# A change to a kernel

A Trainium2 kernel in raw Bass. Each change is traced through the code before it is run; then its result is given, and at the end why.

## The inputs

From the reference program:

~~~python
kernel_name = 'mk_prb_d2_jaxref_r8_3b395b'
~~~

The reference program's inputs, by name, type and shape:

~~~text
L0_attn_x: float32 [4, 512, 128]
L0_attn_w_qkv: float32 [128, 384]
L0_attn_w_out: float32 [128, 128]
L0_ffn_router_w: float32 [128, 8]
L0_ffn_router_b: float32 [8]
L0_ffn_we_gate: float32 [8, 128, 128]
L0_ffn_we_up: float32 [8, 128, 128]
L0_ffn_we_down: float32 [8, 128, 128]
L1_attn_Wq: float32 [128, 128]
L1_attn_bq: float32 [128]
L1_attn_Wk: float32 [128, 128]
L1_attn_bk: float32 [128]
L1_attn_Wv: float32 [128, 128]
L1_attn_bv: float32 [128]
L1_attn_Wo: float32 [128, 128]
L1_attn_bo: float32 [128]
L1_attn_Wks: float32 [128]
L1_attn_bks: float32 []
L1_ffn_w_gate: float32 [352, 128]
L1_ffn_w_up: float32 [352, 128]
L1_ffn_w_down: float32 [128, 352]
~~~

## The kernel

This version passes the check below. Parts that the changes do not touch are left out, as marked.

~~~python
from contextlib import ExitStack
import numpy as np
import concourse.bass as bass
from concourse import mybir
F32 = mybir.dt.float32
BF16 = mybir.dt.bfloat16
U32 = mybir.dt.uint32
ALU = mybir.AluOpType
ACT = mybir.ActivationFunctionType
AX = mybir.AxisListType
P = 128
C = 128
B = 4
T = 512
NB = T // P
H = 16
D = C // H
SCALE = float(1.0 / np.sqrt(D))
EXPERTS = 8
# ... lines 20 to 23 left out
FF = 352
FBLK = 16
# ... lines 26 to 53 left out
    at, cols, n = {}, [], 0
    for k, a in f.items():
        at[k] = (n, n + a.shape[1])
        n += a.shape[1]
        cols.append(a.astype(np.float32))
    return at, np.ascontiguousarray(np.concatenate(cols, axis=1))
MAX_TILES0 = [(qb, list(range(h, h + n))) for qb, n in ((3, 1), (2, 1), (1, 2), (0, 4)) for h in range(0, H, n)]
MAX_TILES1 = [(qb, list(range(h, h + n))) for qb, n in ((0, 8), (1, 4), (2, 4), (3, 4)) for h in range(0, H, n)]
# ... lines 62 to 65 left out
EXP_TILES1 = [(t, g) for t in range(NB) for g in ((0, 8) if t == 0 else (0, 8, None))]
RING = 4
# ... lines 68 to 84 left out
def schedule():
    order = []
    tiles0, tiles1 = iter(range(len(MAX_TILES0))), iter(range(len(MAX_TILES1)))
    def add(*names):
        order.extend((name, None) if isinstance(name, str) else name for name in names)
    def maxima0(count):
        for _ in range(count):
# ... lines 92 to 94 left out
        for _ in range(count):
# ... lines 96 to 112 left out
    for n, (t, g) in enumerate(EXP_TILES1):
# ... lines 114 to 119 left out
        if t and g == 8:
            add(("copy_out1", t - 1))
        if t and g is None:
            add(("turn_out1", t - 1), ("divide1", t - 1))
    add(("values1", NB - 1), ("copy_out1", NB - 1), "statisticsn")
    maxima0(MAX0_OUT[0])
    add(("turn_out1", NB - 1), ("divide1", NB - 1), "normalizen")
    maxima0(MAX0_OUT[1])
    add("out1", "xqT1", "att1")
    for t in range(NB):
        if t not in FFN_LATE:
            maxima0(MAX0_BY_FFN[t])
            add(("ffn_in1", t), ("ffn_mul1", t))
    maxima0(len(MAX_TILES0) - sum(name == "score0" for name, _ in order))
    add("negate0", ("ffn_in1", FFN_LATE[0]), "turn_maxima0", ("ffn_mul1", FFN_LATE[0]), "xTn", "inn",
        ("ffn_in1", FFN_LATE[1]), "splitn", ("ffn_mul1", FFN_LATE[1]), "routern")
    for s in range(16):
# ... lines 137 to 140 left out
        if kb == 0:
            if g:
                add(("copy_out0", g - 1))
            add(("quantize_h1", g))
        if kb == 1 and g:
            add(("ffn_turn1", g - 1))
        if kb == 2 and g:
            add(("turn_out0", g - 1), ("divide0", g - 1))
        if kb == 3 and g:
            add(("ffn_out1", g - 1))
        if kb in (1, 3):
            add(("weights0", s // 2))
# ... lines 153 to 158 stand in the diff
        def sb(name, shape, dt=F32):
            return ctx.enter_context(nc.sbuf_tensor(name, shape, dt))
        per_batch = {}
        def sig(name, raises):
            per_batch[name] = raises
            return ctx.enter_context(nc.semaphore(name))
        def at(signal, b, k):
            return b * per_batch[signal.name] + k
        scores = [ctx.enter_context(nc.psum_tensor(f"scores{n}", [P, 1024], F32)) for n in range(2)]
        o_ps = ctx.enter_context(nc.psum_tensor("o_ps", [P, 512], F32))
        gu_ps = ctx.enter_context(nc.psum_tensor("gu_ps", [P, 1024], F32))
        y_ps = ctx.enter_context(nc.psum_tensor("y_ps", [P, 512], F32))
        g_ps, u_ps = gu_ps[:, 0:512], gu_ps[:, 512:1024]
        score_banks = [tile[:, a:a + 512] for tile in scores for a in (0, 512)]
        def max_bank(n):
            if n < BESIDE:
                return score_banks[2 + n % 2]
# ... lines 176 to 182 stand in the diff
        constb = sb("constb", [P, NBF], BF16)
        def cf(name):
            a, b = CAT[name]
            return const[:, a - NBF:b - NBF]
        def cb(name):
            a, b = CAT[name]
            return constb[:, a:b]
        wqkv = sb("wqkv", [P, 3 * C])
        wout0 = sb("wout0", [P, C])
        wrouter = sb("wrouter", [P, EXPERTS])
        brouter = sb("brouter", [P, EXPERTS])
        wgu = sb("wgu", [P, EXPERTS, 2 * C])
        wdown0 = sb("wdown0", [P, EXPERTS, C])
        wq1 = sb("wq1", [P, C])
        wk1 = sb("wk1", [P, C])
        wv1 = sb("wv1", [P, C])
        wo1 = sb("wo1", [P, C])
        bq1 = sb("bq1", [P, 1])
        bk1 = sb("bk1", [P, 1])
        bv1 = sb("bv1", [P, C])
        bo1 = sb("bo1", [P, C])
# ... lines 204 to 206 left out
        wgate1 = sb("wgate1", [P, FF])
        wup1 = sb("wup1", [P, FF])
        wdown1 = sb("wdown1", [P, 3, C])
        xs = sb("xs", [P, NB, C])
# ... lines 211 to 214 left out
        xn = [sb(f"xn{n}", [P, NB, C]) for n in range(2)]
# ... lines 216 to 225 left out
        probs = [sb(f"probs{n}", [P, 1024]) for n in range(RING)]
# ... lines 227 to 242 left out
        sg = sb("sg", [P, NB, C])
        hb = [sb(f"hb{n}", [P, NB, C]) for n in range(2)]
        hT = sb("hT", [P, T])
        x1 = sb("x1", [P, NB, C])
        x1b = sb("x1b", [P, NB, C])
# ... lines 248 to 263 left out
        hf = sb("hf", [P, NB, FF])
        hqT = [sb(f"hqT{n}", [P, 3, P]) for n in range(2)]
        tie = mask_kq
        qval, qmag = qf, srow
        xqT, sgf = onT, sg[:, :, :].rearrange("p t c -> p (t c)")[:, 0:FF]
        flat = hf[:, :, :].rearrange("p t f -> p (t f)")
# ... lines 270 to 281 stand in the diff
        setup_step = sig("setup_step", 0)
        table_ready = sig("table_ready", 0)
        wf_ready = sig("wf_ready", 0)
        wT_psum = sig("wT_psum", 0)
# ... lines 286 to 291 left out
        xn_ready = pair("xn_ready", 1)
# ... lines 293 to 315 left out
        o_normed = pair("o_normed", 4)
        onT_psum = pair("onT_psum", 1)
        onT_ready = pair("onT_ready", 1)
        att_psum = pair("att_psum", 1)
        router_psum = sig("router_psum", 1)
        logits_ready = sig("logits_ready", 1)
# ... lines 322 to 332 left out
        x1b_ready = sig("x1b_ready", 1)
# ... lines 334 to 343 left out
        vg_psum = sig("vg_psum", 1)
        vgath_ready = sig("vgath_ready", 1)
        maskA_psum = sig("maskA_psum", 1)
        maskA_ready = sig("maskA_ready", 1)
# ... lines 348 to 354 stand in the diff
        ff_psum = sig("ff_psum", NB)
        ff_silu = sig("ff_silu", NB)
        hf_ready = sig("hf_ready", NB)
        hq_ready = sig("hq_ready", NB)
# ... lines 359 to 361 left out
        result_ready = sig("result_ready", 1)
        stored = sig("stored", 16)
        def blk(t):
            return slice(P * t, P * t + P)
# ... lines 366 to 380 stand in the diff
            def load_x(b):
                sp.dma_start(xs[:, :, :], ins["L0_attn_x"][bass.ds(b, 1)].rearrange("a (n p) c -> p (a n) c", p=P)
# ... lines 383 to 395 stand in the diff
                load(dst[:, :], ins[f"L1_attn_{name}"].rearrange("(c a) -> c a", a=1))
            for dst, name in ((bv1, "bv"), (bo1, "bo")):
                load(dst[:, :], ins[f"L1_attn_{name}"].partition_broadcast(P))
            load(bks[:, :], ins["L1_attn_bks"].partition_broadcast(P))
            assert load.n == N_WEIGHTS, load.n
            for w, name in enumerate(("L1_ffn_w_gate", "L1_ffn_w_up")):
                sp.dma_start(wfn[:, 3 * w * P:(3 * w + 2) * P].rearrange("p (a k) -> p a k", a=2),
                             ins[name][0:2 * P, :].rearrange("(a p) k -> p a k", p=P)).then_inc(ffn_loaded, 16)
                sp.dma_start(wfn[0:96, (3 * w + 2) * P:(3 * w + 3) * P], ins[name][2 * P:FF, :]).then_inc(ffn_loaded, 16)
            sp.dma_start(wfn[:, 6 * P:6 * P + FF], ins["L1_ffn_w_down"]).then_inc(ffn_loaded, 16)
            def bounce(b, l):
                sp.wait_ge(q_split[l], at(q_split[l], b, 1))
                sp.dma_start(dq[l].rearrange("s c t -> c s t"), qparts[l][:, :, :]).then_inc(bounced[l], 16)
                sp.wait_ge(k_split[l], at(k_split[l], b, 1))
                sp.dma_start(dk[l].rearrange("s c t -> c s t"), kparts[l][:, :, :]).then_inc(bounced[l], 16)
            def stack(b, l):
                sp.wait_ge(bounced[l], at(bounced[l], b, 32))
                for n, (pq, pk) in enumerate(TERMS):
                    rows = slice(D * n, D * n + D)
                    sp.dma_start(qs[l][rows, :, :], dq[l][pq].rearrange("(h d) t -> d h t", d=D)).then_inc(stacked[l], 16)
                    sp.dma_start(ks[l][rows, :, :], dk[l][pk].rearrange("(h d) t -> d h t", d=D)).then_inc(stacked[l], 16)
            def stack_maxima(b, l):
                sp.wait_ge(neg_copied[l], at(neg_copied[l], b, 1))
                for a in range(SPLITS):
                    sp.dma_start(qs[l][KROWS + a:KROWS + a + 1, :, :],
                                 negT[l][H * a:H * a + H, :]).then_inc(neg_stacked[l], 16)
            def turn(i, j, n):
                if j is not None:
                    bounce(j, 1)
                    stack(j, 1)
                if n is not None:
                    sp.wait_ge(moe_added, at(moe_added, i, 1))
                    load_x(n)
                if j is not None:
                    stack_maxima(j, 1)
                if i is not None:
                    stack_maxima(i, 0)
                if n is not None:
                    bounce(n, 0)
                    sp.wait_ge(exp_psum[0], at(exp_psum[0], i, EXPS0))
                    stack(n, 0)
            bounce(0, 0)
            sp.wait_ge(rows_set, ROWS_SET[0])
            stack(0, 0)
            turn(0, None, 1)
            sp.wait_ge(rows_set, ROWS_SET[1])
# ... lines 442 to 446 left out
        def _(pe):
            s0, s1 = scores
            def transposes(dst, src, ident, mark):
                for n, s in enumerate(src):
                    last = nc.tensor.transpose(dst[n], s, ident)
                last.then_inc(mark, 1)
            def to_feature_major(b, l, bank):
                pe.wait_ge(xn_ready[l], at(xn_ready[l], b, 1))
                transposes([bank[:, blk(t)] for t in range(NB)], [xn[l][:, t, :] for t in range(NB)],
                           cf("ident32"), xnT_psum[l])
            def negated_maxima(b, l):
# ... lines 458 to 460 left out
                transposes([ob[0:SPLITS * H, blk(t)] for t in range(NB)],
                           [negparts[l][:, t].rearrange("p s h -> p (s h)") for t in range(NB)],
                           cb("ident"), neg_psum[l])
            def turn_out(b, l, n):
                pe.wait_ge(o_copied[l], at(o_copied[l], b, n + 1))
                if n:
                    pe.wait_ge(o_normed[l], at(o_normed[l], b, n))
                transposes([g_ps[:, blk(t)] for t in range(NB)], [oraw[n % 2][:, blk(t)] for t in range(NB)],
                           cf("ident32"), oT_psum[l])
            def project_out(b, l, w):
                pe.wait_ge(o_normed[l], at(o_normed[l], b, 4))
                transposes([u_ps[:, blk(t)] for t in range(NB)], [on[:, t, :] for t in range(NB)],
                           cf("ident32"), onT_psum[l])
                pe.wait_ge(onT_ready[l], at(onT_ready[l], b, 1))
                for t in range(NB):
                    last = nc.tensor.matmul(y_ps[:, blk(t)], onT[:, blk(t)], w[:, :], start=True, stop=True)
                last.then_inc(att_psum[l], 1)
            def project_in0(b, j):
                pe.wait_ge(xnT_ready[0], at(xnT_ready[0], b, 1))
# ... lines 480 to 486 stand in the diff
                last.then_inc(router_psum, 1)
            def values_in0(b, previous):
                if previous is None:
                    pe.wait_ge(q_split[0], at(q_split[0], b, 1))
                else:
                    pe.wait_ge(exp_done[0], at(exp_done[0], previous, EXPS0))
                for t in range(NB):
                    last = nc.tensor.matmul(s0[:, blk(t)], xnT[:, blk(t)], wqkv[:, 2 * C:], start=True, stop=True)
                last.then_inc(v_psum[0], 1)
            def expert_in(b, previous, e, half):
                if e:
                    pe.wait_ge(h_ready, at(h_ready, b, 2 * e - 1 + half))
                elif previous is not None:
                    if half == 0:
                        pe.wait_ge(o_normed[0], at(o_normed[0], previous, 4))
                    else:
                        pe.wait_ge(onT_ready[0], at(onT_ready[0], previous, 1))
                for t in (2 * half, 2 * half + 1):
                    last = nc.tensor.matmul(gu_ps[:, 256 * t:256 * t + 256], xnT[:, blk(t)], wgu[:, e, :],
                                            start=True, stop=True)
                last.then_inc(gu_psum, 1)
            def expert_turn(b, e):
# ... lines 509 to 511 left out
                transposes([o_ps[:, blk(t)] for t in range(NB)], [hb[e % 2][:, t, :] for t in range(NB)],
                           cf("ident32"), hT_psum)
            def expert_out(b, previous, e):
                pe.wait_ge(hT_ready, at(hT_ready, b, e + 1))
                if e == 0 and previous is not None:
                    pe.wait_ge(x1_ready, at(x1_ready, previous, 1))
                elif e == 0:
                    pe.wait_ge(logits_ready, at(logits_ready, b, 1))
# ... lines 520 to 547 left out
            def exp_tiles0(b, following, s):
                kb = STEPS0[s][1]
                for n, (u, heads) in enumerate(EXP_TILES0):
                    if u != s:
                        continue
                    if n == 0:
                        pe.wait_ge(neg_stacked[0], at(neg_stacked[0], b, 48))
                        pe.wait_ge(max_done[0], at(max_done[0], b, MAXIMA0))
                        if following is not None:
                            pe.wait_ge(k_split[0], at(k_split[0], following, 1))
# ... lines 558 to 589 left out
            def values_in1(b):
# ... lines 591 to 677 left out
            def exp_tile1(b, n):
# ... lines 679 to 685 left out
                for bank in range(2):
# ... lines 687 to 689 left out
                    for k in range(4):
                        if h0 is not None:
                            h = h0 + 4 * bank + k
                            last = nc.tensor.matmul(part[:, k, :], ks[1][0:MROWS, h, EXT * t:EXT * t + P],
                                                    qs[1][0:MROWS, h, blk(t)], start=False, stop=(k == 3))
                            continue
                        for half in range(2):
                            h = 2 * (4 * bank + k) + half
                            last = nc.tensor.matmul(part[TOPK * half:TOPK * half + TOPK, k, :],
                                                    ks[1][0:MROWS, h, EXT * t - TOPK:EXT * t],
                                                    qs[1][0:MROWS, h, blk(t)], start=False, stop=(k == 3),
                                                    tile_position=(0, TOPK * half))
                last.then_inc(exp_psum[1], 1)
            def values1(b, t):
                tiles = [n for n, (u, _) in enumerate(EXP_TILES1) if u == t]
# ... lines 705 to 710 left out
                for g in range(4):
                    for k in range(4):
                        h = 4 * g + k
                        last = nc.tensor.matmul(o_ps[32 * k:32 * k + VW, blk(g)], vaug[1][:, t, h, :],
                                                probs[tiles[h // 8] % RING][:, P * (h % 8):P * (h % 8) + P],
                                                start=True, stop=True, tile_position=(0, 32 * k))
                    for k in ((0, 2) if t else ()):
                        h = 4 * g + k
                        last = nc.tensor.matmul(o_ps[32 * k:32 * k + 2 * GW, blk(g)],
                                                vgath[:, t - 1, h:h + 2, :].rearrange("p h v -> p (h v)"),
# ... lines 721 to 751 stand in the diff
                last.then_inc(ffn_out_done, 1)
# ... lines 753 to 758 stand in the diff
                    pe.wait_ge(hqT_ready, at(hqT_ready, j, NB))
                    pe.wait_ge(result_ready, at(result_ready, j, 1))
                elif following is not None:
                    pe.wait_ge(logits_ready, at(logits_ready, following, 1))
                project_out(b, 0, wout0)
            def enter(b, i, j):
                if i is not None:
                    pe.wait_ge(max_done[0], at(max_done[0], i, MAXIMA0))
                to_feature_major(b, 0, s1[:, 512:1024])
            def turn_weights(w):
# ... lines 769 to 771 left out
                for n in range(3):
                    rows, cols = (96 if n == 2 and w < 2 else P), (96 if n == 2 and w == 2 else P)
                    last = nc.tensor.transpose(u_ps[0:cols, P * n:P * n + rows],
                                               wfn[0:rows, (3 * w + n) * P:(3 * w + n) * P + cols],
                                               cf("ident32")[0:rows, 0:rows])
                last.then_inc(wT_psum, 1)
            def turn(i, j, following):
                first = j is None
                previous = j
                for name, b, k in active(i, j, following):
# ... lines 782 to 809 left out
                    elif name == "xT1":
# ... lines 811 to 813 left out
                    elif name == "turn_scores1":
                        key_score_columns(b)
                    elif name == "ranks1":
                        ranks(b)
                    elif name == "gather1":
                        gather(b)
                    elif name == "keys_in1":
                        project_gathered(b)
                    elif name == "gathered_in1":
                        gathered_in(b)
                    elif name == "ranks_qk1":
                        slot_ranks(b)
                    elif name == "ranks_kq1":
                        slot_ranks_turned(b)
                    elif name == "values_in1":
                        values_in1(b)
                    elif name == "score1":
                        max_tile1(b, i, k)
                    elif name == "turn_maxima1":
                        negated_maxima(b, 1)
                    elif name == "exp1":
                        exp_tile1(b, k)
                    elif name == "values1":
                        values1(b, k)
                    elif name == "turn_out1":
                        turn_out(b, 1, k)
# ... lines 840 to 860 stand in the diff
            turn(B - 1, B - 2, None)
            turn(None, B - 1, None)
        @block.vector
        def _(dve):
            setup_steps = [0]
            def setup(ins):
# ... lines 867 to 880 stand in the diff
                link(nc.vector.reciprocal(qrec[0:rows, 0:groups], qscale[0:rows, 0:groups]))
                link(nc.vector.tensor_scalar(qrec[0:rows, 0:groups], qrec[0:rows, 0:groups], 1.0 - 2.0 ** -22, None, ALU.mult))
                link(nc.vector.tensor_tensor(g3(v), g3(src), each(qrec), ALU.mult))
                link(nc.vector.tensor_scalar(m.bitcast(U32), v.bitcast(U32), 0x7F800000, None, ALU.bitwise_and))
                link(nc.vector.tensor_scalar(m, m, 1.0, 1.5 * 2.0 ** 22, ALU.max, ALU.mult))
                link(nc.vector.tensor_tensor(v, v, m, ALU.add))
                link(nc.vector.tensor_tensor(v, v, m, ALU.subtract))
                return nc.vector.tensor_tensor(g3(dst), g3(v), each(qscale), ALU.mult)
            steps = [0, 0, 0]
            def step(b, l, ins):
                steps[l] += 1
                ins.then_inc(vec_step[l], 1)
                dve.wait_ge(vec_step[l], at(vec_step[l], b, steps[l]))
            ENTRY = (2, 1)
            def statistics(b, l, src):
                if l == 0:
                    dve.wait_ge(x_loaded, at(x_loaded, b, 16))
                for t in range(NB):
                    last = nc.vector.bn_stats(stats[l][:, t, :], src[:, t, :])
                step(b, ENTRY[l], last)
# ... lines 901 to 903 left out
                step(b, ENTRY[l], last)
                nc.vector.tensor_scalar(var[l][:, :], mv[l][:, :, 1], EPS, None, ALU.add).then_inc(var_ready[l], 1)
            def normalize_tokens(b, l, src):
                dve.wait_ge(rstd_ready[l], at(rstd_ready[l], b, 1))
                for t in range(NB):
                    last = nc.vector.tensor_scalar(xn[l][:, t, :], src[:, t, :], mv[l][:, t, 0:1], rstd[l][:, t:t + 1],
                                                   ALU.subtract, ALU.mult)
                last.then_inc(xn_ready[l], 1)
# ... lines 912 to 928 left out
            def divide_by_sums(b, l, n):
# ... lines 930 to 933 left out
                dst = (on[:, :, 32 * n:32 * n + 32].rearrange("p t (k d) -> p t k d", d=D) if l == 0
                       else on[:, n, :].rearrange("p (a k d) -> p a k d", a=4, d=D))
                nc.vector.tensor_tensor(dst, o4[:, :, :, 0:D], s3.unsqueeze(3).broadcast_to([P, 4, 4, D]),
                                        ALU.mult).then_inc(o_normed[l], 1)
                dve.wait_ge(o_normed[l], at(o_normed[l], b, n + 1))
            def router_best(b):
                dve.wait_ge(router_psum, at(router_psum, b, 1))
                nc.vector.tensor_tensor(
                    logits[:, :, :], y_ps[:, 0:NB * EXPERTS].rearrange("p (t e) -> p t e", t=NB),
                    brouter[:, :].unsqueeze(1).broadcast_to([P, NB, EXPERTS]), ALU.add).then_inc(logits_ready, 1)
                dve.wait_ge(logits_ready, at(logits_ready, b, 1))
# ... lines 945 to 976 left out
            def maxima0(b, n):
# ... lines 978 to 981 left out
                src = bank[:, 0:k * (qb + 1) * P].rearrange("p (h k) -> p h k", h=k)
# ... lines 983 to 989 left out
                step(b, 1, nc.vector.scalar_tensor_tensor(tie[:, t, :], srow[:, blk(t)], scol[:, t:t + 1], cf("before"),
                                                          ALU.is_equal, ALU.mult))
# ... lines 992 to 1027 left out
            def masks(b):
                dve.wait_ge(maskA_psum, at(maskA_psum, b, 1))
                nc.vector.tensor_scalar(mask_qk[:, 0:P + EXT], scores[0][:, 0:P + EXT], TOPK - 0.5, MASKED,
                                        ALU.is_gt, ALU.mult)
                nc.vector.tensor_scalar(mask_qk[:, P + EXT:SLOTS], scores[0][:, 512:512 + 2 * EXT], TOPK - 0.5, MASKED,
                                        ALU.is_gt, ALU.mult).then_inc(maskA_ready, 1)
            def masks_turned(b):
                dve.wait_ge(maskB_psum, at(maskB_psum, b, 1))
                nc.vector.tensor_scalar(mask_kq[:, :, :], scores[0][:, 0:T].rearrange("p (t q) -> p t q", t=NB),
                                        TOPK - 0.5, MASKED, ALU.is_gt, ALU.mult)
                nc.vector.tensor_scalar(
                    mask_gq[:, :, :], scores[0][:, 512:896].rearrange("p (t q) -> p t q", t=NB - 1),
                    cf("slot_limit"), MASKED, ALU.is_gt, ALU.mult).then_inc(maskB_ready, 1)
            def maxima1(b, n):
                t, heads = MAX_TILES1[n]
                dve.wait_ge(max_psum[1], at(max_psum[1], b, n + 1))
                k, width = len(heads), P if t == 0 else EXT
                src = scores[n % 2][:, :].rearrange("p (a w) -> p a w", a=2)[:, :, 0:k // 2 * width]
# ... lines 1046 to 1063 stand in the diff
                dve.wait_ge(k_rounded[0], at(k_rounded[0], b, 1))
                split(b, 0, kparts[0], scores[0][:, 512:1024], rest, k_split[0])
            def quantize_weights(k):
# ... lines 1067 to 1073 stand in the diff
                else:
                    setup(ins)
            def copy_weights(w):
                dve.wait_ge(wT_psum, w + 1)
                if w < 2:
                    nc.vector.tensor_copy((wgate1, wup1)[w][:, :], u_ps[:, 0:FF]).then_inc(wT_copied, 1)
                else:
                    nc.vector.tensor_copy(wdown1[:, 0:2, :], u_ps[:, 0:256].rearrange("p (n c) -> p n c", n=2))
                    nc.vector.tensor_copy(wdown1[0:96, 2, :], u_ps[0:96, 256:384]).then_inc(wT_copied, 1)
            def turn(i, j, following):
                first = j is None
                steps[:] = [0, 0, 0]
                for name, b, k in active(i, j, following):
                    if name == "expert_mul0":
                        expert_product(b, *k)
                    elif name == "moe0":
                        dve.wait_ge(expert_done, at(expert_done, b, EXPERTS))
                        if j is not None:
                            dve.wait_ge(x1b_ready, at(x1b_ready, j, 1))
                        nc.vector.tensor_tensor(x1[:, :, :], y3, xs[:, :, :], ALU.add).then_inc(moe_added, 1)
# ... lines 1094 to 1106 left out
                    elif name == "att0":
                        dve.wait_ge(att_psum[0], at(att_psum[0], b, 1))
                        dve.wait_ge(moe_added, at(moe_added, b, 1))
                        nc.vector.tensor_tensor(x1[:, :, :], y3, x1[:, :, :], ALU.add).then_inc(x1_ready, 1)
# ... lines 1111 to 1113 left out
                    elif name == "normalizen":
                        normalize_tokens(b, 0, xs)
# ... lines 1116 to 1120 left out
                    elif name == "statistics1":
                        statistics(b, 1, x1)
                    elif name == "normalize1":
                        normalize_tokens(b, 1, x1)
                    elif name == "values_in1":
                        values_own(b)
                    elif name == "ahead1":
                        keys_ahead(b, k)
                    elif name == "picks1":
                        picks(b)
                    elif name == "split_q1":
                        dve.wait_ge(q_rounded[1], at(q_rounded[1], b, 1))
                        split(b, 1, qparts[1], qf[:, :], qf[:, :], q_split[1])
                    elif name == "split_k1":
                        dve.wait_ge(k_rounded[1], at(k_rounded[1], b, 1))
                        split(b, 1, kparts[1], kf, kf, k_split[1])
                    elif name == "gathered1":
                        gathered_ahead(b)
                        values_gathered(b)
                    elif name == "masks_qk1":
                        masks(b)
                    elif name == "masks_kq1":
                        masks_turned(b)
                    elif name == "max1":
                        maxima1(b, k)
# ... lines 1146 to 1182 stand in the diff
            turn(None, B - 1, None)
        @block.scalar
        def _(act):
            def copy(dst, src, mark):
                nc.scalar.activation(dst, src, ACT.Copy).then_inc(mark, 1)
# ... lines 1188 to 1190 left out
            def copy_heads(b, l):
                act.wait_ge(onT_psum[l], at(onT_psum[l], b, 1))
                copy(onT[:, :], u_ps, onT_ready[l])
# ... lines 1194 to 1198 left out
            def expert_silu(b, e, half):
                act.wait_ge(gu_psum, at(gu_psum, b, 2 * e + half + 1))
                two = slice(2 * half, 2 * half + 2)
                nc.scalar.activation(sg[:, two, :], gu_ps[:, :].rearrange("p (t w) -> p t w", t=NB)[:, two, 0:C],
# ... lines 1203 to 1208 left out
            def exponentials0(b, n):
                s, heads = EXP_TILES0[n]
                act.wait_ge(exp_psum[0], at(exp_psum[0], b, n + 1))
                if n >= 2 * RING:
                    act.wait_ge(pv_done[0], at(pv_done[0], b, EXP_TILES0[n - 2 * RING][0] + 1))
# ... lines 1214 to 1241 left out
            def exponentials1(b, n):
                act.wait_ge(exp_psum[1], at(exp_psum[1], b, n + 1))
                if n >= RING:
                    act.wait_ge(pv_done[1], at(pv_done[1], b, EXP_TILES1[n - RING][0] + 1))
                nc.scalar.activation(probs[n % RING][:, :], scores[n % 2][:, :], ACT.Exp, scale=SCALE
                                     ).then_inc(exp_done[1], 1)
            def ffn_silu(b, t):
                act.wait_ge(ff_psum, at(ff_psum, b, t + 1))
                if t:
                    act.wait_ge(hf_ready, at(hf_ready, b, t))
                nc.scalar.activation(sgf, g_ps[:, 0:FF], ACT.Silu).then_inc(ff_silu, 1)
# ... lines 1253 to 1268 left out
            def turn(i, j, following):
                for name, b, k in active(i, j, following):
# ... lines 1271 to 1278 left out
                    elif name == "exp0":
                        for n, (s, _) in enumerate(EXP_TILES0):
# ... lines 1281 to 1290 left out
                    elif name == "xT1":
# ... lines 1292 to 1295 left out
                    elif name == "gather1":
                        copy_gathered(b)
                    elif name == "keys_in1":
                        round_keys(b)
                    elif name == "gathered_in1":
                        gathered_scores(b)
                    elif name == "turn_maxima1":
                        copy_maxima(b, 1)
                    elif name == "exp1":
                        exponentials1(b, k)
                    elif name == "out1":
                        copy_heads(b, 1)
                    elif name == "xqT1":
                        act.wait_ge(xqT_psum, at(xqT_psum, b, 1))
                        copy(xqT[:, :], g_ps, xqT_ready)
                    elif name == "ffn_in1":
# ... lines 1312 to 1318 stand in the diff
            act.wait_ge(first_loaded, 16 * N_FIRST)
            feature_major0(0)
# ... lines 1321 to 1328 stand in the diff
            turn(None, B - 1, None)
            act.wait_ge(stored, 16 * B)
        @block.gpsimd
        def _(pool):
            sets = []
            for l in range(2):
                for rows in (slice(32, 64), slice(64, KROWS)):
                    sets += [(qs[l][rows, :, :].bitcast(F32), 0.0), (ks[l][rows, :, :].bitcast(F32), 0.0)]
                sets += [(ks[l][KROWS:MROWS, :, :], 1.0), (vaug[l][:, :, :, D + 1:], 0.0), (vaug[l][:, :, :, D:D + 1], 1.0)]
            for half in range(2):
                r = slice(TOPK * half, TOPK * half + TOPK)
# ... lines 1340 to 1346 stand in the diff
            for k, (dst, value) in enumerate(sets):
                nc.gpsimd.memset(dst, value).then_inc(rows_set, 1)
                pool.wait_ge(rows_set, k + 1)
            def deviation(b, l):
                pool.wait_ge(var_ready[l], at(var_ready[l], b, 1))
                nc.gpsimd.tensor_tensor(rstd[l][:, :], var[l][:, :], cf("minus_half"), ALU.pow).then_inc(rstd_ready[l], 1)
            def turn(i, j, following):
                for name, b, k in active(i, j, following):
                    if name == "statistics1":
                        deviation(b, 1)
                        pool.wait_ge(x1_ready, at(x1_ready, b, 1))
                        nc.gpsimd.tensor_tensor(x1b[:, :, :], x1[:, :, :], bo1[:, :].unsqueeze(1).broadcast_to([P, NB, C]),
                                                ALU.add).then_inc(x1b_ready, 1)
                    elif name == "statisticsn":
                        deviation(b, 0)
                    elif name == "exp1" and k < 2:
                        pool.wait_ge(exp_done[1], at(exp_done[1], b, k + 1))
                        p3 = probs[k][:, :].rearrange("p (h q) -> p h q", q=P)
                        nc.gpsimd.tensor_tensor(p3, p3, cf("times").unsqueeze(1).broadcast_to([P, 8, P]),
                                                ALU.mult).then_inc(times_done, 1)
# ... lines 1367 to 1372 stand in the diff
            turn(None, B - 1, None)
_TURNED = ("L1_attn_Wq", "L1_attn_Wk", "L1_attn_Wv", "L1_attn_Wo")
def kernel(**inputs):
    import concourse.bacc as _bacc
# ... lines 1377 to 1381 left out
    inputs["constants"] = shape_constants()[1]
# ... lines 1383 to 1391 left out
    out = nc.dram_tensor("out_0", (B, T, C), F32, kind="ExternalOutput").ap()
# ... lines 1393 to 1395 left out
~~~

## The check

Each version is built for the chip and then run in the instruction-level simulator with its race detector on. The run must end, and the outputs must be finite and agree with the reference within bounds. A version can fail by a data race, a semaphore race, a deadlock, NaN or inf, wrong values, a read of memory that it has not written, or a refusal by the build. The simulator fills memory that was never written with NaN and refuses most reads of bytes that still belong to an earlier tile.

## Change 1, to the kernel above

~~~diff
--- before.py
+++ after.py
@@ -153,6 +153,32 @@
     add(("ffn_turn1", NB - 1), ("values0", 15), ("copy_out0", 3), ("ffn_out1", NB - 1), "result1",
         ("turn_out0", 3), ("divide0", 3), "valuesn", "out0", "att0")
     return order
+def last_schedule():
+    order = []
+    def add(*names):
+        order.extend((name, None) if isinstance(name, str) else name for name in names)
+    add("statistics1", "normalize1", "xT1", "in1", "quantize1", "values_in1", "turn_scores1", "xqT1", ("ahead1", 0),
+        ("ahead1", 1), ("ffn_in1", 0), ("ahead1", 2), ("ahead1", 3), "ranks1", ("ffn_mul1", 0), ("ffn_in1", 1), "picks1",
+        "gather1", "split_q1", ("ffn_mul1", 1), "keys_in1", ("ffn_in1", 2), "split_k1", "gathered_in1",
+        ("ffn_mul1", 2), "gathered1", ("ffn_in1", 3), "ranks_qk1", "masks_qk1", "ranks_kq1", ("ffn_mul1", 3),
+        "masks_kq1", ("quantize_h1", 0), ("ffn_turn1", 0), ("ffn_out1", 0))
+    for n in range(len(MAX_TILES1)):
+        add(("score1", n), ("max1", n))
+    add("negate1", "turn_maxima1", ("quantize_h1", 1), ("ffn_turn1", 1), ("ffn_out1", 1), ("quantize_h1", 2))
+    for n, (t, g) in enumerate(EXP_TILES1):
+        add(("exp1", n))
+        if n == 0:
+            add(("ffn_turn1", 2), ("ffn_out1", 2), ("quantize_h1", 3))
+        if n == 4:
+            add(("ffn_turn1", 3), ("ffn_out1", 3), "result1")
+        if t and g == 0:
+            add(("values1", t - 1))
+        if t and g == 8:
+            add(("copy_out1", t - 1))
+        if t and g is None:
+            add(("turn_out1", t - 1), ("divide1", t - 1))
+    add(("values1", NB - 1), ("copy_out1", NB - 1), ("turn_out1", NB - 1), ("divide1", NB - 1), "out1", "att1")
+    return order
 def build(nc, ins, out, debug=None):
     CAT, _ = shape_constants()
     with ExitStack() as ctx:
@@ -176,7 +202,7 @@
             if n < EARLY:
                 return (u_ps, y_ps[:, :])[(n - BESIDE) % 2]
             return score_banks[(n - EARLY) % 4]
-        ORDER = schedule()
+        ORDER, LAST_ORDER = schedule(), last_schedule()
         NCONST = max(b for _, b in CAT.values())
         NBF = CAT["slot"][1]
         const = sb("const", [P, NCONST - NBF])
@@ -270,12 +296,17 @@
         kf = flat[:, 0:SLOTS]
         pick = flat[:, SLOTS:SLOTS + (NB - 1) ** 2 * TOPK].rearrange("p (j r) -> p j r", j=NB - 1)
         wfn = flat
+        hf_last = wgu[:, :, :].rearrange("p e f -> p (e f)")[:, 0:NB * FF].rearrange("p (t f) -> p t f", t=NB)
+        hb_flat = [h[:, :, :].rearrange("p t c -> p (t c)") for h in hb]
+        ffn_rooms = {False: (xn[1], hf, (qval, qmag)), True: (xs, hf_last, hb_flat)}
         dq = [nc.dram_tensor(f"dq{n}", [SPLITS, C, T], BF16).ap() for n in range(2)]
         dk = [nc.dram_tensor(f"dk{n}", [SPLITS, C, KEYS[n]], BF16).ap() for n in range(2)]
         def pair(name, raises, raises1=None):
             return [sig(name + "0", raises), sig(name + "1", raises if raises1 is None else raises1)]
         table_loaded = sig("table_loaded", 0)
+        btable_loaded = sig("btable_loaded", 0)
         first_loaded = sig("first_loaded", 0)
+        experts_loaded = sig("experts_loaded", 0)
         weights_loaded = sig("weights_loaded", 0)
         ffn_loaded = sig("ffn_loaded", 0)
         rows_set = sig("rows_set", 0)
@@ -348,7 +379,7 @@
         maskB_psum = sig("maskB_psum", 1)
         maskB_ready = sig("maskB_ready", 1)
         times_done = sig("times_done", 2)
-        att1_added = sig("att1_added", 1)
+        y1_added = sig("y1_added", 1)
         xq_ready = sig("xq_ready", 1)
         xqT_psum = sig("xqT_psum", 1)
         xqT_ready = sig("xqT_ready", 1)
@@ -366,15 +397,14 @@
         def half_probs(n):
             n %= 2 * RING
             return probs[n // 2][:, 512 * (n % 2):512 * (n % 2) + 512]
-        N_FIRST, N_WEIGHTS, N_FFN = 3, 14, 5
+        N_FIRST, N_EXPERTS, N_WEIGHTS, N_FFN = 3, 4, 10, 5
         block = ctx.enter_context(nc.Block())
         def active(i, j, n):
             batch = {"0": i, "1": j, "n": n}
-            return [(name, batch[name[-1]], k) for name, k in ORDER if batch[name[-1]] is not None]
+            return [(name, batch[name[-1]], k) for name, k in (LAST_ORDER if i is None else ORDER)
+                    if batch[name[-1]] is not None]
         @block.sync
         def _(sp):
-            sp.dma_start(probs[RING - 1][:, 0:NBF], ins["constants"][:, 0:NBF]).then_inc(table_loaded, 16)
-            sp.dma_start(const[:, :], ins["constants"][:, NBF:]).then_inc(table_loaded, 16)
             def load(dst, src):
                 sp.dma_start(dst, src).then_inc(weights_loaded, 16)
                 load.n += 1
@@ -383,13 +413,15 @@
                              ).then_inc(x_loaded, 16)
             load.n = 0
             load_x(0)
+            sp.dma_start(const[:, :], ins["constants"][:, NBF:]).then_inc(table_loaded, 16)
             for dst, src in ((wqkv[:, :], ins["L0_attn_w_qkv"]), (wrouter[:, :], ins["L0_ffn_router_w"]),
                              (brouter[:, :], ins["L0_ffn_router_b"].partition_broadcast(P))):
                 sp.dma_start(dst, src).then_inc(first_loaded, 16)
+            sp.dma_start(probs[RING - 1][:, 0:NBF], ins["constants"][:, 0:NBF]).then_inc(btable_loaded, 16)
             for e, name in enumerate(("L0_ffn_we_gate", "L0_ffn_we_up")):
-                load(wgu[:, :, e * C:(e + 1) * C], ins[name].rearrange("e c f -> c e f"))
-            load(wdown0[:, :, :], ins["L0_ffn_we_down"].rearrange("e f c -> f e c"))
-            load(wout0[:, :], ins["L0_attn_w_out"])
+                sp.dma_start(wgu[:, :, e * C:(e + 1) * C], ins[name].rearrange("e c f -> c e f")).then_inc(experts_loaded, 16)
+            sp.dma_start(wdown0[:, :, :], ins["L0_ffn_we_down"].rearrange("e f c -> f e c")).then_inc(experts_loaded, 16)
+            sp.dma_start(wout0[:, :], ins["L0_attn_w_out"]).then_inc(experts_loaded, 16)
             for dst, name in ((wq1, "Wq"), (wk1, "Wk"), (wv1, "Wv"), (wo1, "Wo")):
                 load(dst[:, :], ins[f"L1_attn_{name}"])
             for dst, name in ((bq1, "bq"), (bk1, "bk"), (wks_col, "Wks")):
@@ -480,7 +512,7 @@
                 nc.tensor.matmul(s0[:, 0:512], wqkv[:, 0:C], xnT[:, :], start=True, stop=True).then_inc(q_psum[0], 1)
                 nc.tensor.matmul(s0[:, 512:1024], wqkv[:, C:2 * C], xnT[:, :], start=True, stop=True).then_inc(k_psum[0], 1)
                 if j is not None:
-                    pe.wait_ge(att1_added, at(att1_added, j, 1))
+                    pe.wait_ge(y1_added, at(y1_added, j, 1))
                 for t in range(NB):
                     last = nc.tensor.matmul(y_ps[:, t * EXPERTS:(t + 1) * EXPERTS], xnT[:, blk(t)], wrouter[:, :],
                                             start=True, stop=True)
@@ -721,31 +753,37 @@
                                                 probs[tiles[2] % RING][:, P * (h // 2):P * (h // 2) + P],
                                                 start=False, stop=True, tile_position=(0, 32 * k), skip_group_check=True)
                 last.then_inc(pv_done[1], 1)
-            def ffn_turn_in(b):
+            def ffn_turn_in(b, last_turn):
                 pe.wait_ge(xq_ready, at(xq_ready, b, 1))
-                pe.wait_ge(o_normed[1], at(o_normed[1], b, 4))
-                transposes([g_ps[:, blk(t)] for t in range(NB)], [xn[1][:, t, :] for t in range(NB)], cf("ident32"), xqT_psum)
-            def ffn_in(b, t):
+                if not last_turn:
+                    pe.wait_ge(o_normed[1], at(o_normed[1], b, 4))
+                xq = ffn_rooms[last_turn][0]
+                transposes([g_ps[:, blk(t)] for t in range(NB)], [xq[:, t, :] for t in range(NB)], cf("ident32"), xqT_psum)
+            def ffn_in(b, last_turn, t):
                 if t == 0:
                     pe.wait_ge(xqT_ready, at(xqT_ready, b, 1))
-                    pe.wait_ge(onT_ready[1], at(onT_ready[1], b, 1))
+                    if not last_turn:
+                        pe.wait_ge(onT_ready[1], at(onT_ready[1], b, 1))
                 else:
                     pe.wait_ge(hf_ready, at(hf_ready, b, t))
                 nc.tensor.matmul(g_ps[:, 0:FF], xqT[:, blk(t)], wgate1[:, :], start=True, stop=True)
                 nc.tensor.matmul(u_ps[:, 0:FF], xqT[:, blk(t)], wup1[:, :], start=True, stop=True).then_inc(ff_psum, 1)
-            def ffn_turn(b, t):
+            def ffn_turn(b, last_turn, t):
                 pe.wait_ge(hq_ready, at(hq_ready, b, t + 1))
                 if t:
                     pe.wait_ge(hqT_ready, at(hqT_ready, b, t))
+                else:
+                    pe.wait_ge(hf_ready, at(hf_ready, b, NB))
+                h = ffn_rooms[last_turn][1]
                 for n, (a, w) in enumerate(FCH):
-                    last = nc.tensor.transpose(u_ps[0:w, P * n:P * n + P], hf[:, t, a:a + w], cf("ident32"))
+                    last = nc.tensor.transpose(u_ps[0:w, P * n:P * n + P], h[:, t, a:a + w], cf("ident32"))
                 last.then_inc(hqT_psum, 1)
-            def ffn_out(b, following, t):
+            def ffn_out(b, following, last_turn, t):
                 pe.wait_ge(hqT_ready, at(hqT_ready, b, t + 1))
-                if t == 0:
-                    pe.wait_ge(att1_added, at(att1_added, b, 1))
-                    if following is not None:
-                        pe.wait_ge(logits_ready, at(logits_ready, following, 1))
+                if t == 0 and not last_turn:
+                    pe.wait_ge(y1_added, at(y1_added, b, 1))
+                if t == 0 and following is not None:
+                    pe.wait_ge(logits_ready, at(logits_ready, following, 1))
                 for n, (a, w) in enumerate(FCH):
                     last = nc.tensor.matmul(y_ps[:, blk(t)], hqT[t % 2][0:w, n, :], wdown1[0:w, n, :],
                                             start=(n == 0), stop=(n == 2))
@@ -753,6 +791,8 @@
             def projected1(b, i):
                 if i is not None:
                     pe.wait_ge(max_done[0], at(max_done[0], i, EARLY))
+                else:
+                    pe.wait_ge(y1_added, at(y1_added, b, 1))
                 project_out(b, 1, wo1)
             def projected0(b, j, following):
                 if j is not None:
@@ -840,21 +880,23 @@
                     elif name == "out1":
                         projected1(b, i)
                     elif name == "xqT1":
-                        ffn_turn_in(b)
+                        ffn_turn_in(b, i is None)
                     elif name == "ffn_in1":
-                        ffn_in(b, k)
+                        ffn_in(b, i is None, k)
                     elif name == "ffn_turn1":
-                        ffn_turn(b, k)
+                        ffn_turn(b, i is None, k)
                     elif name == "ffn_out1":
-                        ffn_out(b, following, k)
+                        ffn_out(b, following, i is None, k)
             pe.wait_ge(first_loaded, 16 * N_FIRST)
-            pe.wait_ge(table_ready, 1)
+            pe.wait_ge(table_loaded, 16)
             enter(0, None, None)
             project_in0(0, None)
             values_in0(0, None)
+            pe.wait_ge(experts_loaded, 16 * N_EXPERTS)
+            pe.wait_ge(table_ready, 1)
+            turn(0, None, 1)
             pe.wait_ge(weights_loaded, 16 * N_WEIGHTS)
             pe.wait_ge(table_ready, 2)
-            turn(0, None, 1)
             pe.wait_ge(rows_set, ROWS_SET[1])
             with pe.Fori(1, B - 1) as i:
                 turn(i, i - 1, i + 1)
@@ -867,14 +909,14 @@
                 ins.then_inc(setup_step, 1)
                 setup_steps[0] += 1
                 dve.wait_ge(setup_step, setup_steps[0])
-            def quantize(src, dst, groups, link):
+            def quantize(src, dst, groups, scratch, link):
                 rows = src.shape[0]
                 n = groups * FBLK
                 def g3(x):
                     return x.rearrange("p (g k) -> p g k", k=FBLK)
                 def each(x):
                     return x[0:rows, 0:groups].unsqueeze(2).broadcast_to([rows, groups, FBLK])
-                v, m = qval[0:rows, 0:n], qmag[0:rows, 0:n]
+                v, m = [x[0:rows, 0:n] for x in scratch]
                 link(nc.vector.tensor_reduce(amax[0:rows, 0:groups], g3(src), AX.X, ALU.max, apply_absolute_value=True))
                 link(nc.vector.tensor_scalar(qscale[0:rows, 0:groups], amax[0:rows, 0:groups], float(np.float32(1 / 6)), 1e-12,
                                              ALU.mult, ALU.max))
@@ -1046,18 +1088,28 @@
                 nc.vector.tensor_reduce(negm[1][:, t, heads[0]:heads[0] + k].rearrange("p (a h) -> p a h", a=2),
                                         src.rearrange("p a (h s) -> p a h s", s=width), AX.X, ALU.max,
                                         negate=True).then_inc(max_done[1], 1)
-            def quantize_x(b):
-                quantize(xn[1][:, :, :].rearrange("p t c -> p (t c)"), xn[1][:, :, :].rearrange("p t c -> p (t c)"),
-                         NB * C // FBLK, lambda ins: step(b, 1, ins)).then_inc(xq_ready, 1)
+            def quantize_x(b, last_turn):
+                xq, _, scratch = ffn_rooms[last_turn]
+                quantize(xn[1][:, :, :].rearrange("p t c -> p (t c)"), xq[:, :, :].rearrange("p t c -> p (t c)"),
+                         NB * C // FBLK, scratch, lambda ins: step(b, 1, ins)).then_inc(xq_ready, 1)
                 dve.wait_ge(xq_ready, at(xq_ready, b, 1))
-            def ffn_product(b, t):
+            def ffn_product(b, last_turn, t):
                 dve.wait_ge(ff_silu, at(ff_silu, b, t + 1))
-                nc.vector.tensor_tensor(hf[:, t, :], sgf, u_ps[:, 0:FF], ALU.mult).then_inc(hf_ready, 1)
-            def quantize_h(b, t):
+                h = ffn_rooms[last_turn][1]
+                nc.vector.tensor_tensor(h[:, t, :], sgf, u_ps[:, 0:FF], ALU.mult).then_inc(hf_ready, 1)
+            def quantize_h(b, last_turn, t):
                 dve.wait_ge(hf_ready, at(hf_ready, b, t + 1))
-                quantize(hf[:, t, :], hf[:, t, :], FF // FBLK, lambda ins: step(b, 1, ins)).then_inc(hq_ready, 1)
+                _, h, scratch = ffn_rooms[last_turn]
+                quantize(h[:, t, :], h[:, t, :], FF // FBLK, scratch, lambda ins: step(b, 1, ins)).then_inc(hq_ready, 1)
                 dve.wait_ge(hq_ready, at(hq_ready, b, t + 1))
             y3 = y_ps[:, :].rearrange("p (t c) -> p t c", t=NB)
+            def add_to_result(b, second):
+                if second:
+                    dve.wait_ge(y1_added, at(y1_added, b, 1))
+                    nc.vector.tensor_tensor(x1b[:, :, :], y3, x1b[:, :, :], ALU.add).then_inc(result_ready, 1)
+                else:
+                    dve.wait_ge(x1b_ready, at(x1b_ready, b, 1))
+                    nc.vector.tensor_tensor(x1b[:, :, :], y3, x1b[:, :, :], ALU.add).then_inc(y1_added, 1)
             def enter(b):
                 dve.wait_ge(q_rounded[0], at(q_rounded[0], b, 1))
                 split(b, 0, qparts[0], scores[0][:, 0:512], rest, q_split[0])
@@ -1067,7 +1119,7 @@
                 if k == 0:
                     dve.wait_ge(ffn_loaded, 16 * N_FFN)
                 rows, a, n = ((P, 0, 256), (96, 256, 128), (P, 384, 256), (96, 640, 128), (P, 768, FF))[k]
-                ins = quantize(wfn[0:rows, a:a + n], wfn[0:rows, a:a + n], n // FBLK, setup)
+                ins = quantize(wfn[0:rows, a:a + n], wfn[0:rows, a:a + n], n // FBLK, (qval, qmag), setup)
                 if k in (1, 3, 4):
                     ins.then_inc(wf_ready, 1)
                     dve.wait_ge(wf_ready, (k + 2) // 2)
@@ -1146,37 +1198,36 @@
                     elif name == "negate1":
                         split_maxima(b, 1)
                     elif name == "quantize1":
-                        quantize_x(b)
+                        quantize_x(b, i is None)
                     elif name == "copy_out1":
                         copy_out(b, 1, k)
                     elif name == "divide1":
                         divide_by_sums(b, 1, k)
                     elif name == "att1":
                         dve.wait_ge(att_psum[1], at(att_psum[1], b, 1))
-                        dve.wait_ge(x1b_ready, at(x1b_ready, b, 1))
-                        nc.vector.tensor_tensor(x1b[:, :, :], y3, x1b[:, :, :], ALU.add).then_inc(att1_added, 1)
+                        add_to_result(b, second=i is None)
                     elif name == "ffn_mul1":
-                        ffn_product(b, k)
+                        ffn_product(b, i is None, k)
                     elif name == "quantize_h1":
-                        quantize_h(b, k)
+                        quantize_h(b, i is None, k)
                     elif name == "result1":
                         dve.wait_ge(ffn_out_done, at(ffn_out_done, b, NB))
-                        dve.wait_ge(att1_added, at(att1_added, b, 1))
-                        nc.vector.tensor_tensor(x1b[:, :, :], y3, x1b[:, :, :], ALU.add).then_inc(result_ready, 1)
+                        add_to_result(b, second=i is not None)
                 for l, batch in enumerate((i, j, following)):
                     assert batch is None or steps[l] == VEC_STEPS[l], steps
-            dve.wait_ge(table_loaded, 32)
-            nc.vector.tensor_copy(constb[:, :], probs[RING - 1][:, 0:NBF]).then_inc(table_ready, 1)
             steps[:] = [0, 0, 0]
             statistics(0, 0, xs)
             normalize_tokens(0, 0, xs)
             dve.wait_ge(first_loaded, 16 * N_FIRST)
             enter(0)
+            dve.wait_ge(table_loaded, 16)
             router_best(0)
             router_weights(0)
+            dve.wait_ge(btable_loaded, 16)
+            nc.vector.tensor_copy(constb[:, :], probs[RING - 1][:, 0:NBF]).then_inc(table_ready, 1)
+            turn(0, None, 1)
             dve.wait_ge(weights_loaded, 16 * N_WEIGHTS)
             nc.vector.tensor_copy(wks[:, :], wks_col[:, 0:1].broadcast_to([P, P])).then_inc(table_ready, 1)
-            turn(0, None, 1)
             with dve.Fori(1, B - 1) as i:
                 turn(i, i - 1, i + 1)
             turn(B - 1, B - 2, None)
@@ -1312,7 +1363,7 @@
                         ffn_silu(b, k)
                     elif name == "ffn_turn1":
                         ffn_copy(b, k)
-                    elif name == "result1":
+                    if name == ("att1" if i is None else "result1"):
                         act.wait_ge(result_ready, at(result_ready, b, 1))
                         act.dma_start(out[bass.ds(b, 1)].rearrange("a (n p) c -> p (a n) c", p=P), x1b[:, :, :]
                                       ).then_inc(stored, 16)
@@ -1321,8 +1372,8 @@
             enter(0)
             router_exp(0)
             values_in0(0)
+            turn(0, None, 1)
             act.wait_ge(weights_loaded, 16 * N_WEIGHTS)
-            turn(0, None, 1)
             with act.Fori(1, B - 1) as i:
                 turn(i, i - 1, i + 1)
             turn(B - 1, B - 2, None)
@@ -1340,7 +1391,7 @@
                 sets += [(vgath[r, :, 1 - half::2, :], 0.0), (vgath[r, :, half::2, D + 1:], 0.0),
                          (vgath[r, :, half::2, D:D + 1], 1.0)]
             assert len(sets) == ROWS_SET[1], len(sets)
-            pool.wait_ge(table_loaded, 32)
+            pool.wait_ge(table_loaded, 16)
             pool.wait_ge(var_ready[0], 1)
             nc.gpsimd.tensor_tensor(rstd[0][:, :], var[0][:, :], cf("minus_half"), ALU.pow).then_inc(rstd_ready[0], 1)
             pool.wait_ge(rstd_ready[0], 1)
@@ -1367,6 +1418,7 @@
                     elif name == "result1":
                         pool.wait_ge(stored, at(stored, b, 16))
             turn(0, None, 1)
+            pool.wait_ge(weights_loaded, 16 * N_WEIGHTS)
             with pool.Fori(1, B - 1) as i:
                 turn(i, i - 1, i + 1)
             turn(B - 1, B - 2, None)
~~~

### Trace

1. Hunks in order.
   - `last_schedule()` adds an order for the turn with `i is None`.
   - `ffn_rooms` gives that turn `xs` for the quantized x, `hf_last` inside `wgu` for the product, and the two `hb` tiles as scratch.
   - New semaphores are `btable_loaded` and `experts_loaded`; `att1_added` becomes `y1_added`. The load counts become 3, 4, 10 and 5.
   - Sync issues `load_x(0)` first, then `const`, the first weights, the bf16 table through `probs[3]`, and the experts.
   - PE's `ffn_*` functions take `last_turn`. `ffn_turn` gains `hf_ready`, and `projected1` gains `y1_added`.
   - DVE's `quantize` takes scratch, and `add_to_result` swaps its signals in the last turn.
   - ACT stores at `att1` in the last turn. PE, DVE, ACT and Pool wait for the layer 1 weights after `turn(0, None, 1)`.

2. Counts. First: `wqkv`, `wrouter`, `brouter` = 3, so 48. Experts: gate, up, down, `wout0` = 4, so 64. Weights: four W, then `bq`, `bk`, `Wks`, then `bv`, `bo`, then `bks` = 10, so 160, and the assertion on `load.n` holds. `table_loaded` now counts one DMA and is waited at its full 16; `btable_loaded` likewise. The Trainium skill (DMA: Bandwidth & Descriptors) says only the full increment shows that the data has landed, and every one of these waits asks for the full total. None is partial.

3. Is `const` read before it lands? PE waits `table_loaded` 16 before `enter`, which uses `ident32`. Pool waits it before `minus_half`. DVE reaches `enter(0)` only through `rstd_ready`, which Pool raises after that wait, and then waits itself before `router_best`. ACT's first work follows a PE transpose. Each reader is covered.

4. Is `constb` read early? The copy now follows `router_weights(0)`. PE in the prologue reads `cf("ident32")`, `wqkv`, `wrouter`; its printed `cb("ident")` is in `negated_maxima`, after `table_ready` 1. The router bodies and `split`'s scratch `rest` are in lines left out, so whether either touches `constb` or `probs[3]` cannot be read here.

5. `probs[3]` is staging. Its first printed overwrite is ACT's exponential, after `exp_psum[0]`. PE raises that inside `turn(0, None, 1)`, past `table_ready` 1, which DVE raises when the copy ends. Closed by `pe.wait_ge(table_ready, 1)` before the turn.

6. Does turn 0 touch a layer 1 weight before its wait? With `j` None no name ending in 1 is active. PE uses `wgu`, `wdown0`, `wout0` (waited at 64) and `wfn`, which DVE gates with `ffn_loaded`. `wks` is copied after turn 0 and PE waits `table_ready` 2. Pool reads `bo1` from turn 1 on, and has its own new wait. ACT's wait likewise precedes the loop. All are covered.

7. Last turn, `xs`. `quantize_x(3, True)` reads `xn[1]` and writes `xs`, 512 columns. The last printed reader of `xs` is DVE's `moe0` for batch 3, and `att0` waits `moe_added` for it. No `load_x` is issued since `n` is None. `xn[1]` stays whole, so PE's transposes cannot be disturbed.

8. `wgu` is 8*256 = 2048 columns and `hf_last` needs 4*352 = 1408. Its readers are batch 3's expert matmuls. The write waits `ff_silu`, which follows `ff_psum`, a later PE matmul; matmuls complete in program order by the skill's TensorE page, so the reads are over. `hb` tiles are fp32 with 512 columns and scratch needs 512 or 352. Their PE readers also lie behind batch 3's output on that same chain. The bitcasts to U32 keep the element size.

9. Why new rooms are needed: `kf` and `pick` lie in `hf`, and `qf`, `srow` hold query and score data until `split_q1` and `ranks1`. In the last turn the FFN writes none of these. `sgf` (in `sg`) and `xqT` (`onT`) are still shared. `onT` was read by batch 3's `project_out`; ACT writes it after `xqT_psum`, later on PE. `copy_heads` rewrites it after `onT_psum[1]`, behind all four `ffn_in`.

10. PSUM, `g_ps` and `u_ps`. `ffn_turn_in` writes `g_ps`; its last reader was `divide0`, and `project_out` had waited `o_normed[0]` 4. `ffn_in(0)` waits `xqT_ready`; `u_ps` was last read by `copy_heads(3, 0)`, and PE waited `onT_ready[0]` before its y matmuls. Trip 2 waits `hf_ready` 2, and `ffn_product` comes after silu, so both banks are free. After trip 3, `ffn_turn(0)` writes `u_ps`: the new `hf_ready` NB wait closes that. Trips 1 to 3 wait `hqT_ready` 1, 2, 3. `turn_out1` 0 comes after those, so `g_ps` is free.

11. Do layer 1's own early stages use these banks? `ranks1`, `gather1` and the rest are partly left out. The printed masks and maxima read `scores` only, and negated maxima use `ob`. In the steady turns layer 1 shares time with experts that hold `gu_ps`, `o_ps` and `y_ps`, which agrees but does not prove the unseen lines.

12. `y_ps`. `ffn_out(0)` drops the `y1_added` wait in the last turn. Its previous reader, `att0` of batch 3, precedes `quantize_h` on DVE, whose `hq_ready` PE waited. `result1` waits `ffn_out_done` 4, and `add_to_result` with `second` False waits `x1b_ready` and raises `y1_added`. `projected1` waits it, then writes `y_ps`. `att1` waits `att_psum[1]` and `y1_added`, adds, and raises `result_ready`. Both signals rise once per batch in either kind of turn.

13. Deadlock search over `LAST_ORDER`. `xqT1` follows `quantize1`. `ffn_in1` 1 needs `hf_ready` 1, and `("ffn_mul1", 0)` precedes it. `ffn_turn1` 0 follows `ffn_mul1` 3. Exp index 4 is (1, None); it waits `pv_done[1]` for t = 0, and `values1` 0 is placed after index 2. `result1` follows `ffn_out1` 3. On Pool, `result1` waits for the store while the store comes only at `att1`. Could Pool still owe work? Its `exp1` k = 0, 1 come first and no printed branch remains for it. ACT reaches `att1` independently.

14. ACT's `elif` became `if`, matching `att1` when `i` is None and `result1` otherwise, once per batch, so `stored` still reaches 64. `steps[1]` keeps its count, since `quantize` makes the same links and the same five calls (x and four h). The Sync turn does not use the order list and its signals still rise.

15. Steady turns: `second=True` now at `result1`, `False` at `att1`, with the former waits kept. The added `hf_ready` NB wait at `ffn_turn` 0 is met before `routern`, where all four `ffn_mul1` are placed. No cycle arises.

16. Weighing: no printed access lacks an order. The riskiest new access is the product written into `wgu`, closed by `dve.wait_ge(ff_silu, at(ff_silu, b, t + 1))` behind PE's in-order matmuls. What remains open is unseen aliasing of scratch with `probs[3]` or the hidden layer 1 banks. The forecast is a pass.

Verdict before the run: it passes the check (chance of passing: 82 in 100).

### Result

The version failed with a data race.

~~~text
RaceCondition: Single-core race (core 0)
READ(xn1) without proper synchronization with prior op WRITE(xn1) which is DVE instruction #1021, but this READ is only synchronized with DVE instructions through #1020.
Prior Instruction I-5777 : DVE TensorScalarPtr wait:S[rstd_ready1]>=4 out=[dt.float32@xn1_set:[[512, 128], [1, 128]]] in=[dt.float32@x1_set:[[512, 128], [1, 128]], dt.float32@mv1_set:[[8, 128], [1, 1]], dt.float32@rstd1_set:[[4, 128], [1, 1]]] op0=AluOpType.subtract reverse0=False op1=AluOpType.mult reverse1=False apply_transpose=False is_tensor_scalar_addr=False is_scalar_tensor_tensor=False is_tensor_tensor_scan=False negate_second_output=False 
Current Instruction I-5781 : DVE TensorReduce out=[dt.float32@amax_set:[[96, 128], [1, 32]]] in=[dt.float32@xn1_set:[[512, 128], [16, 32], [1, 16]]] op=AluOpType.max axis=AxisListType.X apply_absolute_value=True  update:S[vec_step1]++1
~~~

## Trying a fix

The message names two DVE instructions on `xn1`: the prior write #1021, the `tensor_scalar` of `normalize_tokens`, and the `tensor_reduce` into `amax` that opens `quantize`. The reader is ordered only through #1020. The write's wait, `rstd_ready1` >= 4, is `at(rstd_ready[1], 3, 1)`, so this is batch 3 in the last turn. `last_schedule` puts "normalize1", "xT1", "in1", "quantize1" in a row. Between the first and the last, DVE has no printed work or wait; in the steady order, intervening work likely supplied one. The last token write raises `xn_ready[1]`, but `quantize_x` never waits for it. The read needs that completion count. A wait inside `quantize_x` binds it to its consumer in either order, without adding waits to layer 0. The other printed new-order reads, `quantize_h` and `add_to_result`, already wait for their producers.

~~~diff
--- before.py
+++ after.py
@@ -1091,4 +1091,5 @@
             def quantize_x(b, last_turn):
                 xq, _, scratch = ffn_rooms[last_turn]
+                dve.wait_ge(xn_ready[1], at(xn_ready[1], b, 1))
                 quantize(xn[1][:, :, :].rearrange("p t c -> p (t c)"), xq[:, :, :].rearrange("p t c -> p (t c)"),
                          NB * C // FBLK, scratch, lambda ins: step(b, 1, ins)).then_inc(xq_ready, 1)
~~~

`xn_ready[1]` rises once per batch, on the fourth token write, so `at(xn_ready[1], b, 1)` orders the reduction after #1021 and the earlier writes. The producer precedes the wait on DVE, so no cycle or new count arises. The risk is a second race of the same kind in a left-out body, such as `values_own` or `split_maxima`, which the compact last order may expose. The known fault is closed, which favours a pass. Chance of passing: 82 in 100.

The patched version passed the check.

The run confirms that completion of the fourth token write orders the reduction; it was not run on a chip. The wait cures the fault and keeps the change. It also applies in the steady turns, where the unpatched order raised no race. The end of `normalize_tokens` is another place. The forecast's "#1021 and the earlier writes" is off: I-5777 carries the `rstd_ready1` wait, so it is the first of four. The steady order's protection was guessed from left-out lines.

## Why change 1 failed

Queue order on DVE is not completion. The Trainium skill (VectorE: DVE Perf Modes) says that the DRAIN after each op does not make a read after a write on the same engine safe. Before the change the protection was likely a wait between the two in the left-out part of `schedule()`.

Harm on a chip is unclear and not run. Three DVE operations stand between the named pair. The adjacent writer, t=3, covers columns 384 to 511, which the reduce reaches only after 384 others. That page measured stale data when a tail was read at once, and one intervening operation removed it.

The trace in hindsight. Step 7 stopped short. It quoted `quantize_x(3, True)` reading `xn[1]` and writing `xs`, then ended with "`xn[1]` stays whole", which covers PE's reads against overwriting. Whether the four DVE writes had finished before DVE's own read was never asked.

Step 14 checked that the number of `step` links was unchanged, but not what preceded the first link. Step 13 walked `LAST_ORDER` for deadlock only, and step 16's "no printed access lacks an order" was therefore false.

The printed code showed it: `normalize_tokens` ends with `last.then_inc(xn_ready[l], 1)` and no wait, and the `tensor_reduce` that opens `quantize` has none before it. The patched version adds only that wait and passes, so the rest of the trace's forecast held under this check.

To carry over. When a change gives a turn its own order, list for each engine which waits no longer stand between a write and a later read. For each read of what the same engine wrote earlier, find a wait or an explicit drain between them that shows the write complete. On DVE the wait can be on a signal that the last such write, or a later DVE compute instruction, raises.
